# Expert stage: output biases of node blocks 1 to 6 moved from a GpSimd sum into per-expert Vector-engine updates

A Trainium2 kernel in raw Bass, reviewed for correctness before it was run.

## The reference

~~~python
import numpy as np
import jax
import jax.numpy as jnp
def _softmax(x, axis=-1):
    return jax.nn.softmax(x, axis=axis)
def _gelu(x):
    return jax.nn.gelu(x, approximate=True)
def _silu(x):
    return jax.nn.silu(x)
def _sigmoid(x):
    return jax.nn.sigmoid(x)
def _layernorm(x, axis=-1, eps=1e-05):
    m = jnp.mean(x, axis=axis, keepdims=True)
    v = jnp.var(x, axis=axis, keepdims=True)
    return (x - m) / jnp.sqrt(v + eps)
def _scatter_add(tgt, idx, src, axis=0):
    return tgt.at[idx].add(src)
def _segment_sum(src, seg, n):
    return jax.ops.segment_sum(src, seg, n)
kernel_name = 'mk_gps_d1_gnn_r8_ccc980'
def setup_inputs(seed: int=0):
    np.random.seed(seed)
    _w = jnp.asarray
    def _rec_inputs():
        import jax
        import jax.numpy as jnp
        _gk = jax.random.key(seed)
        x = -0.0003713 + 1 * jax.random.normal(jax.random.fold_in(_gk, 1), (6250, 256), jnp.float32)
        src = jax.random.randint(jax.random.fold_in(_gk, 2), (200000,), 0, 6250, jnp.int32)
        dst = jnp.minimum((6250 * jax.random.uniform(jax.random.fold_in(_gk, 3), (200000,)) ** 2.0).astype(jnp.int32), 49999)
        _o = jnp.argsort(dst, stable=True)
        src = src[_o]
        dst = dst[_o]
        return (x, src, dst)
    x, src, dst = _rec_inputs()
    def _L0_gnn_setup():
        import jax, jax.numpy as jnp
        import numpy as np
        N_NODES = 6250
        N_EDGES = 100000
        IN_DIM = 256
        N_HEADS = 4
        HEAD_DIM = 64
        NEG_SLOPE = 0.2
        def _gat_conv(x, edge_index, W, att_src, att_dst):
            n = x.shape[0]
            loops = jnp.arange(n, dtype=edge_index.dtype)
            src = jnp.concatenate([edge_index[0], loops])
            dst = jnp.concatenate([edge_index[1], loops])
            xp = (x @ W).reshape(n, N_HEADS, HEAD_DIM)
            a_src = jnp.einsum('nhc,hc->nh', xp, att_src)
            a_dst = jnp.einsum('nhc,hc->nh', xp, att_dst)
            e = jax.nn.leaky_relu(a_src[src] + a_dst[dst], NEG_SLOPE)
            e_max = jax.ops.segment_max(e, dst, num_segments=n)
            e_exp = jnp.exp(e - e_max[dst])
            denom = jax.ops.segment_sum(e_exp, dst, num_segments=n)
            alpha = e_exp / denom[dst]
            out = jax.ops.segment_sum(alpha[:, :, None] * xp[src], dst, num_segments=n)
            return out.reshape(n, N_HEADS * HEAD_DIM)
        key = jax.random.key(seed)
        k1, k2, k3, k4, k5 = jax.random.split(key, 5)
        x = jax.random.normal(k1, (N_NODES, IN_DIM), dtype=jnp.float32)
        edge_index = jax.random.randint(k2, (2, N_EDGES), 0, N_NODES, dtype=jnp.int64)
        w_scale = (2.0 / (IN_DIM + N_HEADS * HEAD_DIM)) ** 0.5
        W = jax.random.normal(k3, (IN_DIM, N_HEADS * HEAD_DIM), dtype=jnp.float32) * w_scale
        a_scale = (2.0 / (1 + HEAD_DIM)) ** 0.5
        att_src = jax.random.normal(k4, (N_HEADS, HEAD_DIM), dtype=jnp.float32) * a_scale
        att_dst = jax.random.normal(k5, (N_HEADS, HEAD_DIM), dtype=jnp.float32) * a_scale
        return {'x': x, 'edge_index': edge_index, 'W': W, 'att_src': att_src, 'att_dst': att_dst}
    _L0_gnn_all = _L0_gnn_setup()
    _L0_gnn_in = {k: v for k, v in _L0_gnn_all.items() if k in ('W', 'att_src', 'att_dst')}
    del _L0_gnn_all
    def _L0_mix_setup():
        import math
        import jax, jax.numpy as jnp
        import numpy as np
        EPS_DIV = 1e-07
        EPS_NORM = 1e-12
        def _l2_normalize(x, axis):
            n = jnp.sqrt(jnp.sum(x * x, axis=axis, keepdims=True))
            return x / jnp.maximum(n, EPS_NORM)
        key = jax.random.key(seed)
        ks = jax.random.split(key, 5)
        b, N, C = (8, 512, 256)
        x = jax.random.normal(ks[0], (b, N, C), dtype=jnp.float32)
        W_qkv = jax.random.normal(ks[1], (C, 3 * C), dtype=jnp.float32) * (1.0 / math.sqrt(C))
        b_qkv = jax.random.normal(ks[2], (3 * C,), dtype=jnp.float32) * 0.02
        W_out = jax.random.normal(ks[3], (C, C), dtype=jnp.float32) * (1.0 / math.sqrt(C))
        b_out = jax.random.normal(ks[4], (C,), dtype=jnp.float32) * 0.02
        return {'x': x, 'W_qkv': W_qkv, 'b_qkv': b_qkv, 'W_out': W_out, 'b_out': b_out}
    _L0_mix_all = _L0_mix_setup()
    _L0_mix_in = {k: v for k, v in _L0_mix_all.items() if k in ('W_qkv', 'b_qkv', 'W_out', 'b_out')}
    del _L0_mix_all
    def _L0_ffn_setup():
        import jax, jax.numpy as jnp
        import numpy as np
        BN_EPS = 0.001
        def _bn(h, g, b, m, v):
            return g * (h - m) * jax.lax.rsqrt(v + BN_EPS) + b
        key = jax.random.key(seed)
        ks = jax.random.split(key, 8)
        B, F, Df = (256, 64, 256)
        E, H, D = (8, 256, 256)
        s1 = 1.0 / np.sqrt(Df)
        s2 = 1.0 / np.sqrt(H)
        return {'x': jax.random.normal(ks[0], (B, F, Df), jnp.float32), 'Wr': jax.random.normal(ks[1], (Df, E), jnp.float32) * s1, 'br': jnp.zeros((E,), jnp.float32), 'W1': jax.random.normal(ks[2], (E, Df, H), jnp.float32) * s1, 'b1': jnp.zeros((E, H), jnp.float32), 'g1': jnp.ones((E, H), jnp.float32), 'be1': jnp.zeros((E, H), jnp.float32), 'm1': jnp.zeros((E, H), jnp.float32), 'v1': jnp.ones((E, H), jnp.float32), 'W2': jax.random.normal(ks[3], (E, H, H), jnp.float32) * s2, 'b2': jnp.zeros((E, H), jnp.float32), 'g2': jnp.ones((E, H), jnp.float32), 'be2': jnp.zeros((E, H), jnp.float32), 'm2': jnp.zeros((E, H), jnp.float32), 'v2': jnp.ones((E, H), jnp.float32), 'Wo': jax.random.normal(ks[4], (E, H, D), jnp.float32) * s2, 'bo': jnp.zeros((E, D), jnp.float32)}
    _L0_ffn_all = _L0_ffn_setup()
    _L0_ffn_in = {k: v for k, v in _L0_ffn_all.items() if k in ('Wr', 'br', 'W1', 'b1', 'g1', 'be1', 'm1', 'v1', 'W2', 'b2', 'g2', 'be2', 'm2', 'v2', 'Wo', 'bo')}
    del _L0_ffn_all
    return {'x': x, 'src': src, 'dst': dst, 'L0_gnn_W': _L0_gnn_in['W'], 'L0_gnn_att_src': _L0_gnn_in['att_src'], 'L0_gnn_att_dst': _L0_gnn_in['att_dst'], 'L0_mix_W_qkv': _L0_mix_in['W_qkv'], 'L0_mix_b_qkv': _L0_mix_in['b_qkv'], 'L0_mix_W_out': _L0_mix_in['W_out'], 'L0_mix_b_out': _L0_mix_in['b_out'], 'L0_ffn_Wr': _L0_ffn_in['Wr'], 'L0_ffn_br': _L0_ffn_in['br'], 'L0_ffn_W1': _L0_ffn_in['W1'], 'L0_ffn_b1': _L0_ffn_in['b1'], 'L0_ffn_g1': _L0_ffn_in['g1'], 'L0_ffn_be1': _L0_ffn_in['be1'], 'L0_ffn_m1': _L0_ffn_in['m1'], 'L0_ffn_v1': _L0_ffn_in['v1'], 'L0_ffn_W2': _L0_ffn_in['W2'], 'L0_ffn_b2': _L0_ffn_in['b2'], 'L0_ffn_g2': _L0_ffn_in['g2'], 'L0_ffn_be2': _L0_ffn_in['be2'], 'L0_ffn_m2': _L0_ffn_in['m2'], 'L0_ffn_v2': _L0_ffn_in['v2'], 'L0_ffn_Wo': _L0_ffn_in['Wo'], 'L0_ffn_bo': _L0_ffn_in['bo']}
def reference(x, src, dst, L0_gnn_W, L0_gnn_att_src, L0_gnn_att_dst, L0_mix_W_qkv, L0_mix_b_qkv, L0_mix_W_out, L0_mix_b_out, L0_ffn_Wr, L0_ffn_br, L0_ffn_W1, L0_ffn_b1, L0_ffn_g1, L0_ffn_be1, L0_ffn_m1, L0_ffn_v1, L0_ffn_W2, L0_ffn_b2, L0_ffn_g2, L0_ffn_be2, L0_ffn_m2, L0_ffn_v2, L0_ffn_Wo, L0_ffn_bo):
    import jax
    import jax.numpy as jnp
    def _L0_gnn_ref(x, edge_index, W, att_src, att_dst):
        import jax, jax.numpy as jnp
        import numpy as np
        N_NODES = 6250
        N_EDGES = 100000
        IN_DIM = 256
        N_HEADS = 4
        HEAD_DIM = 64
        NEG_SLOPE = 0.2
        def _gat_conv(x, edge_index, W, att_src, att_dst):
            n = x.shape[0]
            loops = jnp.arange(n, dtype=edge_index.dtype)
            src = jnp.concatenate([edge_index[0], loops])
            dst = jnp.concatenate([edge_index[1], loops])
            xp = (x @ W).reshape(n, N_HEADS, HEAD_DIM)
            a_src = jnp.einsum('nhc,hc->nh', xp, att_src)
            a_dst = jnp.einsum('nhc,hc->nh', xp, att_dst)
            e = jax.nn.leaky_relu(a_src[src] + a_dst[dst], NEG_SLOPE)
            e_max = jax.ops.segment_max(e, dst, num_segments=n)
            e_exp = jnp.exp(e - e_max[dst])
            denom = jax.ops.segment_sum(e_exp, dst, num_segments=n)
            alpha = e_exp / denom[dst]
            out = jax.ops.segment_sum(alpha[:, :, None] * xp[src], dst, num_segments=n)
            return out.reshape(n, N_HEADS * HEAD_DIM)
        y = _gat_conv(x, edge_index, W, att_src, att_dst)
        return jax.nn.relu(y)
    def _L0_mix_ref(x, W_qkv, b_qkv, W_out, b_out):
        import math
        import jax, jax.numpy as jnp
        import numpy as np
        EPS_DIV = 1e-07
        EPS_NORM = 1e-12
        def _l2_normalize(x, axis):
            n = jnp.sqrt(jnp.sum(x * x, axis=axis, keepdims=True))
            return x / jnp.maximum(n, EPS_NORM)
        b, N, C = x.shape
        qkv = x @ W_qkv + b_qkv
        q, k, v = jnp.split(qkv, 3, axis=2)
        q = q - jnp.mean(q, axis=2, keepdims=True)
        k = k - jnp.mean(k, axis=2, keepdims=True)
        q2 = q * q
        k2 = k * k
        q2s = jnp.sum(q2, axis=2, keepdims=True)
        k2s = jnp.sum(k2, axis=2, keepdims=True)
        k2 = _l2_normalize(k2 / (k2s + EPS_DIV), axis=-2)
        q2 = _l2_normalize(q2 / (q2s + EPS_DIV), axis=-1)
        kv = jnp.einsum('bnc,bnd->bcd', k2, v)
        t2 = jnp.einsum('bnc,bcd->bnd', q2, kv) / math.sqrt(N)
        attn = v + t2
        return attn @ W_out + b_out
    def _L0_ffn_ref(x, Wr, br, W1, b1, g1, be1, m1, v1, W2, b2, g2, be2, m2, v2, Wo, bo):
        import jax, jax.numpy as jnp
        import numpy as np
        BN_EPS = 0.001
        def _bn(h, g, b, m, v):
            return g * (h - m) * jax.lax.rsqrt(v + BN_EPS) + b
        feat = jnp.mean(x, axis=0)
        w = jax.nn.softmax(feat @ Wr + br, axis=-1)
        h = jnp.einsum('bfd,edh->bfeh', x, W1) + b1
        h = jax.nn.relu(_bn(h, g1, be1, m1, v1))
        h = jnp.einsum('bfeh,ehk->bfek', h, W2) + b2
        h = jax.nn.relu(_bn(h, g2, be2, m2, v2))
        y = jnp.einsum('bfeh,ehd->bfed', h, Wo) + bo
        return jnp.einsum('bfed,fe->bfd', y, w)
    edge_index = jnp.stack([src, dst])
    xn = _layernorm(x, axis=-1)
    x = x + _L0_gnn_ref(xn, edge_index, L0_gnn_W, L0_gnn_att_src, L0_gnn_att_dst) + _L0_mix_ref(xn[None], L0_mix_W_qkv, L0_mix_b_qkv, L0_mix_W_out, L0_mix_b_out)[0]
    x = x + _L0_ffn_ref(_layernorm(x, axis=-1)[None], L0_ffn_Wr, L0_ffn_br, L0_ffn_W1, L0_ffn_b1, L0_ffn_g1, L0_ffn_be1, L0_ffn_m1, L0_ffn_v1, L0_ffn_W2, L0_ffn_b2, L0_ffn_g2, L0_ffn_be2, L0_ffn_m2, L0_ffn_v2, L0_ffn_Wo, L0_ffn_bo)[0]
    return x
_drawn_inputs = setup_inputs
def setup_inputs(seed=0):
    import zlib
    import numpy as np
    out = dict(_drawn_inputs(seed))
    spreads = {'L0_ffn_br': (0.0, 0.318),
     'L0_ffn_b1': (0.0, 0.449),
     'L0_ffn_g1': (1.0, 0.2),
     'L0_ffn_be1': (0.0, 0.455),
     'L0_ffn_m1': (0.0, 0.442),
     'L0_ffn_v1': (1.0, 0.6),
     'L0_ffn_b2': (0.0, 0.32),
     'L0_ffn_g2': (1.0, 0.2),
     'L0_ffn_be2': (0.0, 0.336),
     'L0_ffn_m2': (0.0, 0.332),
     'L0_ffn_v2': (1.0, 0.6),
     'L0_ffn_bo': (0.0, 0.1)}
    factors = {'L0_mix_b_out': 4.111}
    for name, (base, spread) in spreads.items():
        noise = np.random.default_rng([zlib.crc32(name.encode()), seed]).standard_normal(out[name].shape)
        drawn = base * np.exp(spread * noise) if base else spread * noise
        out[name] = jnp.asarray(drawn.astype(out[name].dtype))
    for name, factor in factors.items():
        out[name] = (out[name] * factor).astype(out[name].dtype)
    return out
~~~

## The kernel before

This version passed the check below.

Parts that the change does not touch are left out, as marked.

~~~python
from contextlib import ExitStack
import numpy as np
import concourse.bass as bass
from concourse import mybir
ALU = mybir.AluOpType
ACT = mybir.ActivationFunctionType
AX = mybir.AxisListType.X
F32 = mybir.dt.float32
BF16 = mybir.dt.bfloat16
I32 = mybir.dt.int32
I16 = mybir.dt.int16
P = 128
N, D = 6250, 256
HEADS, HD = 4, 64
NB = -(-N // P)
NPAD = NB * P
EDGES = 200000
CH = 4
GE = CH * P
NG = -(-EDGES // GE)
NX = NB - 1
SV = 8
NS = -(-(NG + NX) // SV)
NVT = 448
VT = NVT // P + 1
NGP = NG + 1
IT = -(-NGP * CH // P)
LROWS = NVT
ROWS = max(NGP, IT * P * P // GE)
RING, PACE = 16, 2
IDX = 9
XB, PB = 3, 4
NODST = 7000
BIG = 1.0e34
HC = HD + 1
RW = HEADS * HC
TW = RW + HEADS
AW = RW + 2 * HEADS
MW = 2 * D + 2
E, LN_EPS, BN_EPS, DIV_EPS, NORM_EPS = 8, 1e-5, 1e-3, 1e-7, 1e-12
IB = 7
NI = NB // IB
IN_ = IB * P
HN = IN_ // 2
SLOPE = 0.2
ONE = 1
KP = -(-NB // 2)
PRE = 4
FIN = KP - PRE
C_ID, C_IOTA, C_VALID, C_BOUND, C_THR, C_W = 0, P, 2 * P, 2 * P + NB, 2 * P + NB + 1, 2 * P + NB + 2
# ... lines 51 to 57 left out
class Mem:
# ... lines 59 to 61 left out
    def sb(self, name, shape, dt=F32):
        return self.ctx.enter_context(self.nc.sbuf_tensor(name, shape, dt))
    def ps(self, name, shape, dt=F32):
        return self.ctx.enter_context(self.nc.psum_tensor(name, shape, dt))
    def sem(self, name):
        Mem.sems.append(self.nc.alloc_semaphore(name=name))
# ... lines 68 to 95 left out
def prepare(nc, io, dr, K):
    with ExitStack() as ctx:
        m = Mem(nc, ctx)
        W = Given(m, io, K)
# ... lines 100 to 516 left out
ATTEND_COUNTS = """
# ... lines 518 to 523 left out
def attend(nc, io, dr, K):
    with ExitStack() as ctx:
        m = Mem(nc, ctx)
        xg = K.xg
        OCT = 8
# ... lines 529 to 551 left out
        NM = 3 * HEADS + 1
        FF, FM = CH * HEADS * SV, CH * HEADS * SV + SV * NM
# ... lines 554 to 581 left out
        YV = CH - 1
# ... lines 583 to 607 left out
        FREE = (NS - 1)
        assert FREE * SV - NX >= NG + 1 - RING // 2
        with nc.Block() as block:
# ... lines 611 to 973 left out
            def _(dve):
# ... lines 975 to 1006 left out
                def body(q, i, n):
# ... lines 1008 to 1027 left out
                    dve.tensor_tensor(parts[0].rearrange("p v j h -> p h v j"), kept, bc(last, 1, HEADS), ALU.mult).then_inc(tp1_d, 1)
                    dve.tensor_tensor(tails[:, 0].rearrange("p v j h -> p h v j"), kept, bc(last, 1, HEADS), ALU.mult).then_inc(tail_d, 1)
                    dve.wait_ge(tp1_d, ONE + n(1) + 1)
                    dve.wait_ge(tail_d, ONE + n(2) + 2)
# ... lines 1032 to 1049 left out
                    dve.tensor_tensor(sv_[:].rearrange("p (h v) -> p h v", v=SV), hv(zz[:, 2, :], 0),
                                      bc(gone[:], 1, HEADS), ALU.add).then_inc(sv_d, 1)
                    dve.wait_ge(sv_d, ONE + n(1) + 1)
                    dve.tensor_tensor(sv_[:], sv_[:], st[:, S1:S1 + flat], ALU.max).then_inc(mx_d, 1)
# ... lines 1054 to 1095 left out
                    dve.wait_ge(s3_d, ONE + n(1) + 1)
                    dve.tensor_scalar(sc[:], sc[:], 0.0, None, ALU.min).then_inc(s4_d, 1)
                    dve.wait_ge(fo_d, ONE + n(1) + 1)
                    dve.tensor_copy(fo_v, fo[:]).then_inc(fov_d, 1)
# ... lines 1100 to 1104 left out
                    for v in range(last_visit + 1):
                        if v < last_visit:
                            dve.wait_ge(py_d, ONE + seen(n(1)) + max(v - 1, 0))
                            dve.tensor_tensor(y[v % 2][:, 0:YV].rearrange("p j (h c) -> p j h c", c=HC),
                                              xg[:, bass.ds(slot[v], 1), 0:YV, 0:RW].rearrange("p o j (h c) -> p (o j) h c", c=HC),
                                              bc(w_v[:, v * CH:v * CH + YV, :], 3, HC), ALU.mult).then_inc(y_d, 1)
                        if v == 1 and n(1) < NS - 1:
                            after = visits(following(q, i, n)[2])
# ... lines 1113 to 1138 left out
                def first_scales():
                    dve.wait_ge(first_in, 16)
                    dve.tensor_tensor(small[:, 0, :], rstd[:, 0:IB], rstd[:, 0:IB], ALU.mult).then_inc(fq1_d, 1)
                    dve.wait_ge(fq1_d, ONE + 1)
                    dve.tensor_tensor(small[:, 3, :].unsqueeze(2), K.t7[:, :, D:D + 1], small[:, 0, :].unsqueeze(2), ALU.mult).then_inc(fq1_d, 1)
                    dve.wait_ge(fq1_d, ONE + 2)
                    dve.tensor_scalar(small[:, 3, :], small[:, 3, :], DIV_EPS, None, ALU.add).then_inc(fq1_d, 1)
# ... lines 1146 to 1159 left out
                def first_bases(lo, hi):
                    for j in range(lo, hi):
                        dve.scalar_tensor_tensor(K.yb[0][:, j, :], K.t7[:, j, 0:D], small[:, 5, j:j + 1], K.t7[:, j, D + 2:MW],
                                                 ALU.mult, ALU.add).then_inc(base_d, 1)
                def bias(p):
                    n = width(p)
                    dve.wait_ge(k_d, ONE + p + 1)
                    bank = first_bank(p) if p < PRE else ps_q
                    for k in range(n):
                        at = bank[:, k * D:(k + 1) * D]
                        biased = dve.scalar_tensor_tensor(at, at, rstd[:, 2 * p + k:2 * p + k + 1], K.bk[:], ALU.mult, ALU.add)
                    biased.then_inc(kb_d, 1)
                def scales(p):
                    n = width(p)
# ... lines 1174 to 1198 left out
                def values():
# ... lines 1200 to 1212 left out
                    last.then_inc(kvs_d, 1)
                def split(k, src, n):
                    part = [pair[:, t, k * HEADS:(k + 1) * HEADS, :].rearrange("p h v -> p (h v)") for t in range(3)]
                    rest, done = pair_rest[:, k, :], 8 if k == 0 else 4
# ... lines 1217 to 1225 left out
                def scale(v, blk, n):
                    dve.wait_ge(acc_d, ONE + seen(n(1)) + v)
                    dve.tensor_tensor(sums(blk), sums(blk), bc(hv(fo_v, 0)[:, :, v], 2, HC), ALU.mult).then_inc(sc_d, 1)
                def add_up(v, blk, n):
                    dve.wait_ge(sc_d, ONE + seen(n(1)) + (v + 1))
                    dve.wait_ge(py_d, ONE + seen(n(1)) + (v + 1))
                    dve.tensor_tensor(sums(blk), sums(blk), ps_y[v % 2][:, 0:RW].rearrange("p (h c) -> p h c", c=HC), ALU.add).then_inc(acc_d, 1)
                ahead = {}
                for _ in visits(lambda k: 0):
                    pass
                shift(lambda k: 0)
                bias(0)
                scales(0)
                for p in range(PRE):
                    if p + 1 < PRE:
                        bias(p + 1)
                        scales(p + 1)
                    build(p, 0, 0)
                    columns(p)
                    sums_up(p)
                steps(body)
EXPERT_COUNTS = """
    node_products node_reads hidden_products hidden_done expert_products expert_added
    q_small q_root
    z_based den_done gat_done z_done stats_done_e aggr_done_e var_done_e std_done_e
    rstd_done_e zn_done zt_done lg_done lg_max lg_less lg_exp lg_sum lg_rec wts_done biased settled_e stored
    half_var half_std half_rstd logits turned block_products first_copied joined weight_sums input_sums bias_summed""".split()
def experts(nc, io, dr, K):
    with ExitStack() as ctx:
        m = Mem(nc, ctx)
        w1 = m.sb("w1", [P, 2, E, D])
        w2 = m.sb("w2", [P, 2, E, D])
        wo = m.sb("wo", [P, 2, E, D])
        h1, h2, zt, yb, x7, q7, t7 = K.h1, K.h2, K.zt, K.yb, K.x7, K.q7, K.t7
        bo = m.sb("bo", [P, E, D])
        wts = [m.sb(f"wts{q}", [P, IB, E]) for q in range(2)]
        lg = m.sb("lg", [P, IB, E])
        small = m.sb("small", [P, 10, IB])
        den = m.sb("den", [P, IB, HEADS])
        stats = m.sb("stats_e", [P, IB, 6])
        mv = m.sb("mv_e", [P, IB, 2])
        ps_y = [m.ps(f"ps_ye{i}", [P, 512]) for i in range(2)]
        ps_n = [m.ps(f"ps_n{i}", [P, 512]) for i in range(2)]
        w_in = [m.sem(f"experts_in{e}") for e in range(E)]
        bo_in, mix_in, out_d = m.sem("bo_in"), m.sem("mix_in"), m.sem("out_stored")
        wr_in, blocks_in = m.sem("router_rows_in"), m.sem("blocks_in")
        QD = P // 4
        zr = q7.rearrange("p j c -> p (j c)")
        zr_at = zr.rearrange("p (k i c) -> p k i c", i=4, c=QD)
        x7_at = x7.rearrange("p k j (i c) -> p (k j) i c", c=QD)
        S = K.exp
        HALF = (IB + 1) // 2
        NPR = 2 * IB
        HB = 8
        BP = 7
        JOINS = 5
        LATER_BANK = (3, 1, 0, 2)
        spent = K.acc[:].rearrange("p b a -> p (b a)")
        S1, S2, S4 = (spent[:, k * E * P:(k + 1) * E * P].rearrange("p (e n) -> p e n", n=P) for k in range(3))
        assert 3 * E * P <= 12 * AW and 12 * AW + HN <= 2 * IB * AW
        t_sums = m.sb("t_sums", [P, 2, HN])
        T1, T2, T4 = t_sums[:, 0, :], t_sums[:, 1, :], spent[:, 12 * AW:12 * AW + HN]
        first_product = K.kvw[:].rearrange("p k c -> p (k c)")[:, 0:HN]
        slots = K.h1_and_more
        ps_hs = m.ps("ps_h", [P, 4, 512])
        ps_h = [ps_hs[:, k, :] for k in range(4)]
        mix_room = t7.rearrange("p j c -> p (j c)")
        bsum, bpart = (mix_room[:, k * IB * D:(k + 1) * IB * D].rearrange("p (j c) -> p j c", c=D) for k in range(2))
        def w1_at(kh, mh):
            return w1[:, kh, :, mh * P:(mh + 1) * P]
        def zt_at(q, kh, half):
            return zt[q][:, kh, half * HN:(half + 1) * HN]
        def unit(e, t):
            return t(E) + e
        def in_blocks(u):
            return u - E
        def products_before(u):
            return u * HB if u < E else E * HB + in_blocks(u) * (HB // 2)
        FIRST_BIAS = {1: (0,), 3: (1,), 4: (2,), 5: (3,), 6: (4, 5, 6, 7)}
        def biased_before(u):
            if u < E:
                return IB * sum(len(FIRST_BIAS.get(k, ())) for k in range(u))
            return E * IB + (u // E if u % E == E - 1 else u // E - 1)
        def stages(eng, node, expert):
            for g in range(NI):
                q, more = g % 2, g + 1 < NI
                t = lambda c, g=g: g * c
                for e in range(E):
                    expert(e, q, t)
                    if more:
                        node(e, 1 - q, lambda c: t(c) + c, t)
        with nc.Block() as block:
            @block.sync
            def _(sp):
                def mix_rows(g):
                    sp.dma_start(t7[:], dr["mix"][g * IN_:(g + 1) * IN_, :].rearrange("(j p) c -> p j c", p=P)).then_inc(mix_in, 16)
                def node(k, q, t, before):
                    if k == 0 and before(1) == 0:
                        sp.wait_ge(S["z_done"], ONE + IB)
                        mix_rows(1)
                    elif k == 3:
                        sp.wait_ge(S["zn_done"], ONE + t(IB) + IB)
                        for i in range(4):
                            for d in range(4):
                                sp.dma_start(zr_at[d * QD:(d + 1) * QD, :, i, :], x7_at[i * QD:(i + 1) * QD, :, d, :]).then_inc(blocks_in, 16)
                def expert(e, q, t):
                    if e == E - 1:
                        last = t(1) == NI - 1
                        if t(1) + 2 < NI:
                            sp.wait_ge(S["z_done"], ONE + t(IB) + 2 * IB)
                            sp.wait_ge(S["biased"], ONE + E * IB + t(1))
                            mix_rows(t(1) + 2)
                        for lo, hi in ((0, HALF), (HALF, IB)) if last else ((0, IB),):
                            sp.wait_ge(S["expert_added"], ONE + t(E * IB) + (E - 1) * IB + hi)
                            sp.dma_start(io["out"][t(IN_) + lo * P:t(IN_) + hi * P, :].rearrange("(j p) c -> p j c", p=P),
                                         yb[q][:, lo:hi, :]).then_inc(out_d, 16)
                        if not last:
                            sp.wait_ge(out_d, t(16) + 16)
                            sp.sem_inc(S["stored"], 1)
                for e in range(E):
                    for dst, name in ((w1, "w1"), (w2, "w2"), (wo, "wo")):
                        sp.dma_start(dst[:, :, e, :], io[name][:, :, e, :]).then_inc(w_in[e], 16)
                    if e == 1:
                        sp.dma_start(bo[:].rearrange("p e d -> p (e d)"),
                                     io["b_o"].rearrange("e d -> (e d)").partition_broadcast(P)).then_inc(bo_in, 16)
                for e in range(E):
                    sp.dma_start(K.wrt[e], io["w_rt"][e].partition_broadcast(P)).then_inc(wr_in, 16)
                stages(sp, node, expert)
                sp.wait_ge(out_d, 16 * (NI + 1))
            @block.tensor
            def _(pe):
                ident = K.cst[:, C_ID:C_ID + P]
                def node(k, q, t, before):
                    pass
                def router(q):
                    for j in range(IB):
                        pe.wait_ge(S["node_reads"], ONE + (IB + j if j == 0 else IB + j - 1))
                        for kh in range(2):
                            mm = pe.matmul(ps_n[(IB + j) % 2][:, 0:E], zt[q][:, kh, j * P:(j + 1) * P], K.wr[:, kh, :], start=(kh == 0), stop=(kh == 1))
                        mm.then_inc(S["node_products"], 1)
                def turns(q, t, lo, hi):
                    for j in range(lo, hi):
                        pe.wait_ge(S["node_reads"], ONE + t(NPR) + (j if j == 0 else j - 1))
                        pe.wait_ge(S["zn_done"], ONE + t(IB) + (j + 1))
                        for kh in range(2):
                            mm = pe.transpose(ps_n[j % 2][:, kh * P:(kh + 1) * P], x7[:, kh, j, :], ident)
                        mm.then_inc(S["node_products"], 1)
                def expert(e, q, t):
# ... lines 1374 to 1381 left out
                    for layer in range(2):
                        wl, src = ((w1, zt[q]), (w2, h1))[layer]
                        for half in range(2):
                            if first and layer == 0:
                                if half == 1:
                                    turns(q, t, HALF, IB)
                                pe.wait_ge(S["node_reads"], ONE + (IB if half else HALF))
                            for mh in range(2):
                                g = layer * 4 + half * 2 + mh
# ... lines 1391 to 1401 left out
                def tiles(u, lo, hi):
                    for j in range(lo, hi):
                        if j in (0, HN // P):
                            pe.wait_ge(S["hidden_done"], ONE + u * HB + (4 + 6 + (2 if j else 0)))
                        pe.wait_ge(S["expert_added"], ONE + u * IB + max(j - 1, 0))
                        for kh in range(2):
                            mm = pe.matmul(ps_y[j % 2][:, 0:D], h2[:, kh, j * P:(j + 1) * P], wo[:, kh, u % E, :],
                                           start=(kh == 0), stop=(kh == 1))
                        mm.then_inc(S["expert_products"], 1)
                def in_seven(e, q, t):
                    u = unit(e, t)
                    s = in_blocks(u)
                    def block(bank, weights, nodes):
                        pe.matmul(ps_h[bank][:, 0:HN], weights, nodes, start=True, stop=True).then_inc(S["block_products"], 1)
                    if e == 0:
                        pe.wait_ge(S["turned"], ONE + t(1))
                        pe.wait_ge(S["weight_sums"], ONE + 4)
                        pe.wait_ge(S["input_sums"], ONE + t(4))
                    pe.wait_ge(S["hidden_done"], ONE + u * HB + 3)
                    block(0, w1[:, 0, e, 0:P], zt_at(q, 0, 0))
# ... lines 1422 to 1425 left out
                    tiles(u - 1, 0, 2)
                    pe.wait_ge(S["first_copied"], ONE + s + 1)
                    block(0, S1[:, e, :], T1)
                    pe.wait_ge(S["joined"], ONE + JOINS * s + 1)
                    block(1, w1[:, 1, e, P:2 * P], T4)
                    tiles(u - 1, 2, 4)
# ... lines 1432 to 1446 left out
            def _(act):
# ... lines 1448 to 1452 left out
                def roots(k, t):
                    if k == 0:
                        act.wait_ge(mix_in, t(16))
                        act.activation(small[:, 2, :].unsqueeze(2), t7[:, :, D + 1:D + 2], ACT.Sqrt).then_inc(S["q_root"], 1)
                    elif k == 3:
                        act.wait_ge(S["var_done_e"], ONE + t(1))
                        act.activation(small[:, 9, :], small[:, 8, :], ACT.Sqrt).then_inc(S["std_done_e"], 1)
                def node(k, q, t, before):
                    if before(1) == 0:
                        roots(k, t)
                def turned(q, t, lo, hi):
                    for j in range(lo, hi):
                        product(3, j, t)
                        act.copy(zt[q][:, :, j * P:(j + 1) * P], ps_n[j % 2][:, 0:D].rearrange("p (k n) -> p k n", n=P)).then_inc(S["node_reads"], 1)
                def expert(e, q, t):
# ... lines 1468 to 1472 left out
                    if first:
                        for k, at in enumerate((slice(0, HALF), slice(HALF, IB))):
                            act.wait_ge(S["half_var"], ONE + k + 1)
                            act.activation(small[:, 9, at], small[:, 8, at], ACT.Sqrt).then_inc(S["half_std"], 1)
                            if k == 0:
                                turned(q, t, 0, HALF)
# ... lines 1479 to 1491 left out
                def in_seven(e, q, t):
                    u = unit(e, t)
                    s = in_blocks(u)
                    def relu(layer, half, mh, src):
                        c = 2 * e + mh
                        act.activation((h1, h2)[layer][:, mh, half * HN:(half + 1) * HN], src, ACT.Relu,
                                       bias=K.bnb[:, layer, c:c + 1], scale=K.bns[:, layer, c:c + 1]).then_inc(S["hidden_done"], 1)
                    act.wait_ge(S["block_products"], ONE + BP * s + 1)
                    act.copy(first_product, ps_h[0][:, 0:HN]).then_inc(S["first_copied"], 1)
                    for half, mh, joins in ((0, 0, 1), (1, 1, 3), (0, 1, 4), (1, 0, 5)):
                        act.wait_ge(S["joined"], ONE + JOINS * s + joins)
                        relu(0, half, mh, h1[:, mh, half * HN:(half + 1) * HN])
                    if e == 0:
                        shares_exp(t)
                    if t(1) + 1 < NI:
                        roots(e, lambda c: t(c) + c)
                    for half in range(2):
                        for mh in range(2):
                            act.wait_ge(S["hidden_products"], ONE + products_before(u) + 2 * half + mh + 1)
                            relu(1, half, mh, ps_h[LATER_BANK[2 * half + mh]][:, 0:HN])
                stages(act, node, expert)
            @block.gpsimd
            def _(pool):
                pool.wait_ge(bo_in, 16)
                for g in range(1, NI):
                    pool.wait_ge(S["wts_done"], ONE + g + 1)
                    pool.wait_ge(S["z_done"], ONE + min(g + 2, NI) * IB)
                    for b in range(E):
                        to = bpart if b else bsum
                        if b > 0:
                            pool.wait_ge(S["bias_summed"], ONE + (g - 1) * (2 * E - 1) + 2 * b - 1)
                        pool.tensor_tensor(to, bc(bo[:, b, :], 1, IB), bc(wts[g % 2][:, :, b], 2, D), ALU.mult).then_inc(S["bias_summed"], 1)
                        if b > 0:
                            pool.wait_ge(S["bias_summed"], ONE + (g - 1) * (2 * E - 1) + 2 * b)
                            pool.tensor_tensor(bsum, bsum, bpart, ALU.add).then_inc(S["bias_summed"], 1)
            @block.vector
            def _(dve):
                def step(name, t, ins):
                    ins.then_inc(S[name], 1)
                    dve.wait_ge(S[name], ONE + t(1) + (0 if name == "rstd_done_e" else 1))
                def small_step(k, t, ins):
                    ins.then_inc(S["q_small"], 1)
                    dve.wait_ge(S["q_small"], ONE + 9 * (t(1) - 1) + k)
                def gat(j, t):
                    dve.tensor_tensor(q7[:, j, :].rearrange("p (h c) -> p h c", c=HD),
                                      K.acc[:, t(IB) + j, 0:RW].rearrange("p (h c) -> p h c", c=HC)[:, :, 0:HD],
                                      bc(den[:, j, :], 2, HD), ALU.mult).then_inc(S["gat_done"], 1)
                def shares(t):
                    at = slice(t(IB), t(IB) + IB)
                    step("den_done", t, dve.reciprocal(den[:].unsqueeze(3), K.acc[:, at, 0:RW].rearrange("p j (h c) -> p j h c", c=HC)[:, :, :, HD:HC]))
                def first_nodes(q, t):
                    shares(t)
                    def half_var(k, lo, hi):
                        dve.wait_ge(S["stats_done_e"], ONE + hi)
                        for j in range(lo, hi):
                            dve.bn_aggr(mv[:, j, :], stats[:, j, :]).then_inc(S["aggr_done_e"], 1)
                        dve.wait_ge(S["aggr_done_e"], ONE + hi)
                        dve.tensor_scalar(small[:, 8, lo:hi].unsqueeze(2), mv[:, lo:hi, 1:2], LN_EPS, None, ALU.add).then_inc(S["half_var"], 1)
                    def half_norm(k, lo, hi):
                        dve.wait_ge(S["half_std"], ONE + k + 1)
                        dve.reciprocal(small[:, 9, lo:hi], small[:, 9, lo:hi]).then_inc(S["half_rstd"], 1)
                        dve.wait_ge(S["half_rstd"], ONE + k + 1)
                        for j in range(lo, hi):
                            dve.tensor_scalar(x7[:, :, j, :], yb[q][:, j, :].rearrange("p (k c) -> p k c", c=P), mv[:, j, 0:1], small[:, 9, j:j + 1],
                                              ALU.subtract, ALU.mult).then_inc(S["zn_done"], 1)
                    for j in range(IB):
                        gat(j, t)
                        dve.wait_ge(S["gat_done"], ONE + j + 1)
                        dve.scalar_tensor_tensor(yb[q][:, j, :], q7[:, j, :], 0.0, yb[q][:, j, :], ALU.max, ALU.add).then_inc(S["z_done"], 1)
                        dve.wait_ge(S["z_done"], ONE + j + 1)
                        dve.bn_stats(stats[:, j, :], yb[q][:, j, :]).then_inc(S["stats_done_e"], 1)
                        if j == HALF - 1:
                            half_var(0, 0, HALF)
# ... lines 1565 to 1568 left out
                def node(k, q, t, before):
# ... lines 1570 to 1586 left out
                    elif k == 2:
                        yield from rows_of(q, t, HALF, IB)
                        dve.wait_ge(S["z_done"], ONE + t(IB) + IB)
                        dve.bn_stats(stats[:, IB - 1, :], yb[q][:, IB - 1, :]).then_inc(S["stats_done_e"], 1)
                        dve.wait_ge(S["stats_done_e"], ONE + t(IB) + IB)
                        settle(dve, S["settled_e"])
# ... lines 1593 to 1609 left out
                    elif k == 5:
                        yield from logits(t, 23, 35)
                        dve.wait_ge(blocks_in, 256 * t(1))
                        dve.transpose(zt[q].rearrange("p k n -> p (k n)"), zr).then_inc(S["turned"], 1)
                        yield
                    elif k == 6:
                        yield from logits(t, 35, 49)
                        if t(1) == 1:
                            for name in range(E):
                                dve.wait_ge(w_in[name], 48)
                            dve.tensor_tensor(S1, w1_at(0, 1), w1_at(1, 1), ALU.add).then_inc(S["weight_sums"], 1)
                            dve.wait_ge(S["weight_sums"], ONE + 1)
                            dve.tensor_tensor(S2, S1, w1_at(0, 0), ALU.subtract).then_inc(S["weight_sums"], 1)
                            dve.wait_ge(S["weight_sums"], ONE + 2)
                            dve.tensor_tensor(S4, w1_at(1, 0), S2, ALU.subtract).then_inc(S["weight_sums"], 1)
                    elif k == 7:
                        if t(1) == 1:
                            dve.wait_ge(S["hidden_products"], ONE + (E - 1) * HB + 4)
                            dve.tensor_tensor(w1_at(0, 1), w1_at(0, 0), w1_at(0, 1), ALU.subtract).then_inc(S["weight_sums"], 1)
                        else:
                            dve.wait_ge(S["block_products"], ONE + BP * in_blocks(t(E)))
                        dve.wait_ge(S["turned"], ONE + t(1))
                        dve.tensor_tensor(T1, zt_at(q, 0, 1), zt_at(q, 0, 0), ALU.subtract).then_inc(S["input_sums"], 1)
                        dve.wait_ge(S["input_sums"], ONE + (t(1) - 1) * 4 + 1)
                        dve.tensor_tensor(T2, zt_at(q, 1, 1), T1, ALU.subtract).then_inc(S["input_sums"], 1)
                        dve.tensor_tensor(zt_at(q, 0, 1), zt_at(q, 1, 1), zt_at(q, 0, 1), ALU.subtract).then_inc(S["input_sums"], 1)
                        dve.wait_ge(S["input_sums"], ONE + (t(1) - 1) * 4 + 3)
                        dve.tensor_tensor(T4, zt_at(q, 1, 0), T2, ALU.subtract).then_inc(S["input_sums"], 1)
                        yield
                        yield from logits(t, 49, E * IB)
                        dve.wait_ge(S["logits"], ONE + (t(1) - 1) * (E * IB + 1) + E * IB)
                        dve.tensor_tensor(lg[:], lg[:], bc(K.br[:], 1, IB), ALU.add).then_inc(S["logits"], 1)
                        dve.wait_ge(S["logits"], ONE + (t(1) - 1) * (E * IB + 1) + E * IB + 1)
                        less_max(t)
                def rows_of(q, t, lo, hi):
                    for j in range(lo, hi):
# ... lines 1646 to 1649 left out
                        dve.wait_ge(S["gat_done"], ONE + t(IB) + (j + 1))
                        dve.scalar_tensor_tensor(yb[q][:, j, :], q7[:, j, :], 0.0, yb[q][:, j, :], ALU.max, ALU.add).then_inc(S["z_done"], 1)
                        if j > 0:
                            dve.bn_stats(stats[:, j - 1, :], yb[q][:, j - 1, :]).then_inc(S["stats_done_e"], 1)
                        yield
                def logits(t, lo, hi):
                    for k in range(lo, hi):
                        j, e = divmod(k, E)
                        if k >= 4:
                            dve.wait_ge(S["logits"], ONE + (t(1) - 1) * (E * IB + 1) + k - 3)
                        dve.scalar_tensor_tensor(ps_n[k % 2][:, k // 2 % 2 * D:(k // 2 % 2 + 1) * D].rearrange("p (k c) -> p k c", c=P),
                                                 x7[:, :, j, :], 1.0, K.wrt[e].rearrange("p (k c) -> p k c", c=P), ALU.mult, ALU.mult,
                                                 accum_out=lg[:, j, e:e + 1]).then_inc(S["logits"], 1)
                        yield
                def less_max(t):
                    step("lg_max", t, dve.tensor_reduce(small[:, 3, :], lg[:], AX, ALU.max))
                    dve.tensor_tensor(lg[:], lg[:], bc(small[:, 3, :], 2, E), ALU.subtract).then_inc(S["lg_less"], 1)
                def weights(q, t):
                    dve.wait_ge(S["lg_exp"], ONE + t(1) + 1)
                    step("lg_sum", t, dve.tensor_reduce(small[:, 4, :], lg[:], AX, ALU.add))
                    step("lg_rec", t, dve.reciprocal(small[:, 6, :], small[:, 4, :]))
                    dve.tensor_tensor(wts[q][:], lg[:], bc(small[:, 6, :], 2, E), ALU.mult).then_inc(S["wts_done"], 1)
                def first_weights(q, t):
                    for j in range(IB):
                        dve.wait_ge(S["node_products"], ONE + IB + j + 1)
                        dve.tensor_tensor(lg[:, j, :], ps_n[(IB + j) % 2][:, 0:E], K.br[:], ALU.add).then_inc(S["node_reads"], 1)
                    dve.wait_ge(S["node_reads"], ONE + 2 * IB)
                    less_max(t)
                    weights(q, t)
                def bias(b, q, t):
                    dve.wait_ge(bo_in, 16)
                    dve.wait_ge(S["biased"], ONE + t(E * IB) + b * IB)
                    for j in range(IB):
                        dve.scalar_tensor_tensor(yb[q][:, j, :], bo[:, b, :], wts[q][:, j, b:b + 1], yb[q][:, j, :],
                                                 ALU.mult, ALU.add).then_inc(S["biased"], 1)
                def adds(u, lo, hi):
                    q, e = u // E % 2, u % E
                    if lo == 0:
                        dve.wait_ge(S["z_done"], ONE + u // E * IB + IB)
                        dve.wait_ge(S["wts_done"], ONE + u // E + 1)
                        dve.wait_ge(S["biased"], ONE + biased_before(u))
                        dve.wait_ge(S["expert_added"], ONE + u * IB)
                    for j in range(lo, hi):
                        dve.wait_ge(S["expert_products"], ONE + u * IB + j + 1)
                        dve.scalar_tensor_tensor(yb[q][:, j, :], ps_y[j % 2][:, 0:D], wts[q][:, j, e:e + 1], yb[q][:, j, :],
                                                 ALU.mult, ALU.add).then_inc(S["expert_added"], 1)
                def biased_sum(q, t):
                    dve.wait_ge(S["bias_summed"], ONE + t(2 * E - 1))
                    dve.wait_ge(S["expert_added"], ONE + t(E * IB) + (E - 1) * IB)
                    dve.tensor_tensor(yb[q][:], yb[q][:], bsum, ALU.add).then_inc(S["biased"], 1)
                def in_seven(e, q, t):
                    u = unit(e, t)
                    s = in_blocks(u)
                    work = node(e, 1 - q, lambda c: t(c) + c, t) if t(1) + 1 < NI else iter(())
                    def join(k, products, into, banks, other):
                        dve.wait_ge(S["block_products"], ONE + BP * s + products)
                        dve.wait_ge(S["joined"], ONE + JOINS * s + k - 1)
                        dve.tensor_tensor(into, banks, other, ALU.add).then_inc(S["joined"], 1)
                    dve.wait_ge(S["first_copied"], ONE + s + 1)
                    join(1, 3, slots[:, 0:5:4, :], ps_hs[:, 1:3, 0:HN], bc(first_product, 1, 2))
                    join(2, 4, slots[:, 5, :], ps_h[3][:, 0:HN], slots[:, 4, :])
                    adds(u - 1, 0, 2)
                    join(3, 5, slots[:, 1:4:2, :], bc(ps_h[0][:, 0:HN], 1, 2), slots[:, 4:6, :])
                    join(4, 6, slots[:, 2, :], ps_h[1][:, 0:HN], slots[:, 5, :])
                    adds(u - 1, 2, 4)
                    join(5, 7, slots[:, 1, :], ps_h[2][:, 0:HN], slots[:, 1, :])
                    adds(u - 1, 4, IB)
                    if e == 0:
                        weights(q, t)
                    if e == E - 1:
                        biased_sum(q, t)
                    for _ in work:
                        pass
                    if u == NI * E - 1:
                        adds(u, 0, IB)
                def expert(e, q, t):
                    if t(1) > 0:
                        in_seven(e, q, t)
                        return
                    if e == 0:
                        first_nodes(q, t)
                        first_weights(q, t)
                    u = unit(e, t)
                    if e < E - 1:
                        adds(u, 0, IB)
                        if FIRST_BIAS.get(e, ()):
                            dve.wait_ge(S["expert_added"], ONE + (u + 1) * IB)
                        for b in FIRST_BIAS.get(e, ()):
                            bias(b, q, t)
                def node_first(k, q, t, before):
                    if before(1) == 0:
                        for _ in node(k, q, t, before):
                            pass
                stages(dve, node_first, expert)
def graph_layer(nc, io):
    with ExitStack() as ctx:
        m = Mem(nc, ctx)
        Mem.sems = []
        dr = {"dst": nc.dram_tensor("list_dst", [LROWS, GE], I32).ap(),
              "table": nc.dram_tensor("edge_table", [NPAD, TW], F32).ap(),
              "bq": nc.dram_tensor("bq_row", [D], F32).ap(),
              "mix": nc.dram_tensor("mix_rows", [NPAD, MW], F32).ap()}
        class K:
            cst = m.sb("cst", [P, C_W])
            cstb = m.sb("cstb", [P, 2 * P], BF16)
            acc = m.sb("acc", [P, NB, AW])
            wq, wvo = (m.sb(n, [P, 2, D]) for n in ("wq", "wvo"))
            kvw = m.sb("kvw", [P, 2, D + 1])
            cb = m.sb("cb", [P, D])
# ... lines 1759 to 1796 left out
def kernel(**inputs):
# ... lines 1798 to 1831 left out
    io = {k: nc.dram_tensor(f"in_{k}", v.shape, mybir.dt.from_np(v.dtype), kind="ExternalInput").ap()
          for k, v in given.items()}
    io["out"] = nc.dram_tensor("out_x", (NPAD, D), F32, kind="ExternalOutput").ap()
# ... lines 1835 to 1838 left out
~~~

## The change

The change removes the GpSimd block that summed the eight weighted expert output biases into `bsum` for every node block after the first, and the single Vector add that folded the sum into `yb`. The Vector engine now applies each bias itself with the existing `bias` helper, spread over the expert steps by a new table `LATER_BIAS`, as `FIRST_BIAS` already does for block 0. `biased_before` is rewritten to count the new increments. `t7` no longer holds partial sums, so the prefetch of the mix rows need not wait for `biased`.

~~~diff
--- before.py
+++ after.py
@@ -1248,9 +1248,9 @@
     node_products node_reads hidden_products hidden_done expert_products expert_added
     q_small q_root
     z_based den_done gat_done z_done stats_done_e aggr_done_e var_done_e std_done_e
     rstd_done_e zn_done zt_done lg_done lg_max lg_less lg_exp lg_sum lg_rec wts_done biased settled_e stored
-    half_var half_std half_rstd logits turned block_products first_copied joined weight_sums input_sums bias_summed""".split()
+    half_var half_std half_rstd logits turned block_products first_copied joined weight_sums input_sums""".split()
 def experts(nc, io, dr, K):
     with ExitStack() as ctx:
         m = Mem(nc, ctx)
         w1 = m.sb("w1", [P, 2, E, D])
@@ -1288,10 +1288,8 @@
         first_product = K.kvw[:].rearrange("p k c -> p (k c)")[:, 0:HN]
         slots = K.h1_and_more
         ps_hs = m.ps("ps_h", [P, 4, 512])
         ps_h = [ps_hs[:, k, :] for k in range(4)]
-        mix_room = t7.rearrange("p j c -> p (j c)")
-        bsum, bpart = (mix_room[:, k * IB * D:(k + 1) * IB * D].rearrange("p (j c) -> p j c", c=D) for k in range(2))
         def w1_at(kh, mh):
             return w1[:, kh, :, mh * P:(mh + 1) * P]
         def zt_at(q, kh, half):
             return zt[q][:, kh, half * HN:(half + 1) * HN]
@@ -1301,12 +1299,16 @@
             return u - E
         def products_before(u):
             return u * HB if u < E else E * HB + in_blocks(u) * (HB // 2)
         FIRST_BIAS = {1: (0,), 3: (1,), 4: (2,), 5: (3,), 6: (4, 5, 6, 7)}
+        LATER_BIAS = {0: (0, 1), 1: (2,), 2: (3,), 3: (4,), 5: (5,), 6: (6,), 7: (7,)}
         def biased_before(u):
-            if u < E:
-                return IB * sum(len(FIRST_BIAS.get(k, ())) for k in range(u))
-            return E * IB + (u // E if u % E == E - 1 else u // E - 1)
+            g, e = divmod(u, E)
+            if g == 0:
+                return IB * sum(len(biases(0, k)) for k in range(e))
+            return IB * (g * E + sum(len(biases(g, k)) for k in range(E if e == E - 1 else e + 1)))
+        def biases(g, e):
+            return (FIRST_BIAS if g == 0 else LATER_BIAS).get(e, ())
         def stages(eng, node, expert):
             for g in range(NI):
                 q, more = g % 2, g + 1 < NI
                 t = lambda c, g=g: g * c
@@ -1332,9 +1334,8 @@
                     if e == E - 1:
                         last = t(1) == NI - 1
                         if t(1) + 2 < NI:
                             sp.wait_ge(S["z_done"], ONE + t(IB) + 2 * IB)
-                            sp.wait_ge(S["biased"], ONE + E * IB + t(1))
                             mix_rows(t(1) + 2)
                         for lo, hi in ((0, HALF), (HALF, IB)) if last else ((0, IB),):
                             sp.wait_ge(S["expert_added"], ONE + t(E * IB) + (E - 1) * IB + hi)
                             sp.dma_start(io["out"][t(IN_) + lo * P:t(IN_) + hi * P, :].rearrange("(j p) c -> p j c", p=P),
@@ -1509,22 +1510,8 @@
                         for mh in range(2):
                             act.wait_ge(S["hidden_products"], ONE + products_before(u) + 2 * half + mh + 1)
                             relu(1, half, mh, ps_h[LATER_BANK[2 * half + mh]][:, 0:HN])
                 stages(act, node, expert)
-            @block.gpsimd
-            def _(pool):
-                pool.wait_ge(bo_in, 16)
-                for g in range(1, NI):
-                    pool.wait_ge(S["wts_done"], ONE + g + 1)
-                    pool.wait_ge(S["z_done"], ONE + min(g + 2, NI) * IB)
-                    for b in range(E):
-                        to = bpart if b else bsum
-                        if b > 0:
-                            pool.wait_ge(S["bias_summed"], ONE + (g - 1) * (2 * E - 1) + 2 * b - 1)
-                        pool.tensor_tensor(to, bc(bo[:, b, :], 1, IB), bc(wts[g % 2][:, :, b], 2, D), ALU.mult).then_inc(S["bias_summed"], 1)
-                        if b > 0:
-                            pool.wait_ge(S["bias_summed"], ONE + (g - 1) * (2 * E - 1) + 2 * b)
-                            pool.tensor_tensor(bsum, bsum, bpart, ALU.add).then_inc(S["bias_summed"], 1)
             @block.vector
             def _(dve):
                 def step(name, t, ins):
                     ins.then_inc(S[name], 1)
@@ -1692,12 +1679,8 @@
                     for j in range(lo, hi):
                         dve.wait_ge(S["expert_products"], ONE + u * IB + j + 1)
                         dve.scalar_tensor_tensor(yb[q][:, j, :], ps_y[j % 2][:, 0:D], wts[q][:, j, e:e + 1], yb[q][:, j, :],
                                                  ALU.mult, ALU.add).then_inc(S["expert_added"], 1)
-                def biased_sum(q, t):
-                    dve.wait_ge(S["bias_summed"], ONE + t(2 * E - 1))
-                    dve.wait_ge(S["expert_added"], ONE + t(E * IB) + (E - 1) * IB)
-                    dve.tensor_tensor(yb[q][:], yb[q][:], bsum, ALU.add).then_inc(S["biased"], 1)
                 def in_seven(e, q, t):
                     u = unit(e, t)
                     s = in_blocks(u)
                     work = node(e, 1 - q, lambda c: t(c) + c, t) if t(1) + 1 < NI else iter(())
@@ -1715,12 +1698,13 @@
                     join(5, 7, slots[:, 1, :], ps_h[2][:, 0:HN], slots[:, 1, :])
                     adds(u - 1, 4, IB)
                     if e == 0:
                         weights(q, t)
-                    if e == E - 1:
-                        biased_sum(q, t)
                     for _ in work:
                         pass
+                    dve.wait_ge(S["expert_added"], ONE + u * IB)
+                    for b in biases(t(1), e):
+                        bias(b, q, t)
                     if u == NI * E - 1:
                         adds(u, 0, IB)
                 def expert(e, q, t):
                     if t(1) > 0:
@@ -1731,11 +1715,11 @@
                         first_weights(q, t)
                     u = unit(e, t)
                     if e < E - 1:
                         adds(u, 0, IB)
-                        if FIRST_BIAS.get(e, ()):
+                        if biases(0, e):
                             dve.wait_ge(S["expert_added"], ONE + (u + 1) * IB)
-                        for b in FIRST_BIAS.get(e, ()):
+                        for b in biases(0, e):
                             bias(b, q, t)
                 def node_first(k, q, t, before):
                     if before(1) == 0:
                         for _ in node(k, q, t, before):
~~~

## The check

The check is the build for the chip, then a run in the instruction-level simulator with its race detector on. The run must end, and the outputs must be finite and agree with the reference within bounds. The ways it can end:

A. it passes
B. a data race: two accesses to the same memory (SBUF, PSUM or DRAM) that nothing orders, a PSUM bank conflict among them
C. a semaphore race: a wait that different increments can meet, or an increment or clear that is not ordered with a wait and can change what the wait sees
D. deadlock or hang: instructions wait on each other for ever, whether the build finds the cycle, the simulator stops, or the run times out
E. NaN or inf turns up in an output or on the way
F. wrong values: finite, but they differ from the reference by more than the check allows
G. a read of memory that was never written or still holds another tile's data, or an access out of bounds
H. the build refuses the kernel: no space, an operand or instruction that the hardware rules do not allow, or a check of the builder such as low-precision accumulation
I. the chip stops the program with an error

## The review, before the run

**Counts of `biased`.** `FIRST_BIAS` and `LATER_BIAS` each name biases 0 to 7 once and in order. Each block therefore adds E·IB = 56, and the wait `ONE + t(E * IB) + b * IB` in `bias` matches. `adds(u - 1, ...)` runs inside `in_seven(e)`, after the biases of steps 0 to e-1. For that unit `biased_before` gives `IB * (g * E + ...)` over those same steps. At e = 1 of block 1 it gives 7·(8+2) = 70, and 56+14 have been issued. For the last unit of block 0 it gives 56. The final `adds(u, 0, IB)` follows bias 7. No wait exceeds what has been issued earlier, so no deadlock is visible.

**`yb[q]`.** The new `dve.wait_ge(S["expert_added"], ONE + u * IB)` orders a step's biases after the previous expert's adds. `adds` waits on `biased` before it writes again. Consecutive biases wait on each other. At e = 0 the z rows were already waited for in node step 2 of the previous block. The store waits for the last `expert_added`, which follows every bias. All safe.

**`t7`.** Dropping the SP wait on `biased` is sound. `bsum` and `bpart` no longer live there, and the remaining `z_done` wait follows the readers of the mix rows.

**Leftovers.** `bias_summed`, `biased_sum` and `mix_room` have no visible user left. No PSUM bank changes hands. `bias` waits for `bo_in`. Shapes are those block 0 already uses, and only the addition order changes numerically.

**`wts[q]`.** This is the place that deserves the least trust. `weights(q, t)` ends with `dve.tensor_tensor(wts[q][:], ...).then_inc(S["wts_done"], 1)` and does not wait. The removed GpSimd code waited on `wts_done`, and `adds` still does. `bias` waits only on `bo_in` and `biased`, yet it reads `wts[q][:, j, b:b + 1]` as a per-partition scalar.

In block 0 this is harmless, because `adds(0, ...)` waits on `wts_done` before the first bias at e = 1. In later blocks `LATER_BIAS[0] = (0, 1)` puts two biases in the same step as `weights`. The `adds` of that step belongs to the previous block's last expert. It was issued before `weights` and waited only for that block's `wts_done`.

In blocks 1 to 5 the `work` generator runs in between. Its first step very likely contains `small_step` calls, which wait on Vector instructions issued after the `wts` write. In-order completion would then cover the write.

In block 6, `t(1) + 1 < NI` is 7 < 7, which is false, so `work` is `iter(())`. The Vector stream at e = 0 is then:

- write `wts[0]`, incrementing `wts_done` to ONE+7
- wait `expert_added >= ONE + 48*7`, met by adds issued before the write
- wait `bo_in >= 16`, long met
- wait `biased >= ONE + 336`, met by block 5's biases
- read `wts[0][:, 0, 0:1]`

No wait is tied to the write. The Trainium skill's "VectorE: DVE Perf Modes" page says the drain between Vector instructions does not make a same-engine read-after-write safe. It reports a [P,1] scalar operand read stale where a `tensor_reduce` was the producer and no semaphore stood between.

The rest of the kernel guards such pairs throughout: `step` waits after each statistic, `rows_of` lags `bn_stats` by one row, and `logits` waits even for its scratch slots. That suggests the race detector does not accept program order alone. Bias 1 waits for bias 0 and is therefore covered, so the exposed reads are those of bias 0 in block 6.

Chances: A 8%, B 86%, C 2%, D 1%, E 0.5%, F 1.5%, G 0.5%, H 0.5%, I 0%.

Forecast: B

## The result

The version failed with a data race.

~~~text
RaceCondition: Single-core race (core 0)
READ(wts0) without proper synchronization with prior op WRITE(wts0) which is DVE instruction #6406, but this READ is only synchronized with DVE instructions through #6405.
Prior Instruction I-76689 : DVE TensorTensor wait:S[s_lg_rec]>=8 out=[dt.float32@wts0_set:[[56, 128], [1, 56]]] in=[dt.float32@lg_set:[[56, 128], [1, 56]], dt.float32@small_set+42:[[70, 128], [1, 7], [0, 8]]] op=AluOpType.mult  update:S[s_wts_done]++1
Current Instruction I-76693 : DVE TensorScalarPtr wait:S[s_biased]>=337 out=[dt.float32@xg_set+9714:[[16896, 128], [1, 256]]] in=[dt.float32@bo_set:[[2048, 128], [1, 256]], dt.float32@wts0_set:[[56, 128], [1, 1]], dt.float32@xg_set+9714:[[16896, 128], [1, 256]]] op0=AluOpType.mult reverse0=False op1=AluOpType.add reverse1=False apply_transpose=False is_tensor_scalar_addr=False is_scalar_tensor_tensor=True is_tensor_tensor_scan=False negate_second_output=False  update:S[s_biased]++1
~~~

## The repair

A later version passed the same check. Against the failing version:

~~~diff
--- before.py
+++ after.py
@@ -1696,18 +1696,20 @@
                     join(4, 6, slots[:, 2, :], ps_h[1][:, 0:HN], slots[:, 5, :])
                     adds(u - 1, 2, 4)
                     join(5, 7, slots[:, 1, :], ps_h[2][:, 0:HN], slots[:, 1, :])
                     adds(u - 1, 4, IB)
                     if e == 0:
                         weights(q, t)
                     for _ in work:
                         pass
                     dve.wait_ge(S["expert_added"], ONE + u * IB)
+                    dve.wait_ge(S["wts_done"], ONE + t(1) + 1)
+                    dve.wait_ge(S["z_done"], ONE + t(IB) + IB)
                     for b in biases(t(1), e):
                         bias(b, q, t)
                     if u == NI * E - 1:
                         adds(u, 0, IB)
                 def expert(e, q, t):
                     if t(1) > 0:
                         in_seven(e, q, t)
                         return
                     if e == 0:
~~~

## Why

**The lines.** `weights(q, t)` ends with

`dve.tensor_tensor(wts[q][:], lg[:], bc(small[:, 6, :], 2, E), ALU.mult).then_inc(S["wts_done"], 1)`

It signals `wts_done` but does not wait for it. The change lets `bias(b, q, t)` run in the same step for blocks after the first. `bias` reads `wts[q][:, j, b:b + 1]` as its per-partition scalar, and it waits only on `bo_in` and `biased`. The wait added by the change, `dve.wait_ge(S["expert_added"], ONE + u * IB)`, orders the accumulation in `yb`, not the weights.

**Which trip.** The write waits for `s_lg_rec` at 8. That is `ONE + t(1) + 1` with `ONE = 1`, so the block is 6, the last. The read waits for `s_biased` at 337, which is `ONE + t(E * IB) + b * IB` = 1 + 336 + 0, so it is bias 0. Its `wts0` operand carries no offset, which is row j = 0. The step is e = 0, since `LATER_BIAS[0]` is `(0, 1)`.

**Order of events in that step.**

1. The reciprocal increments `lg_rec`, and the queue waits for it. That covers Vector instructions through #6405.
2. The weights product, #6406, writes `wts0` and raises `wts_done` to 8.
3. `work` is `iter(())`, because `t(1) + 1 < NI` is 7 < 7. No node work runs.
4. `expert_added >= 337`, `bo_in >= 16` and `biased >= 337` are all satisfied by work older than #6406.
5. Bias 0 reads `wts0`.

Nothing in step 4 depends on #6406. The tool therefore counts the read as synchronized through #6405, exactly one instruction short.

The other rows of bias 0 in that block have the same gap, since no wait stands between rows. Bias 1 waits for bias 0's increments, which follow #6406, so it is covered.

**Why it passed before.** The GpSimd loop waited on `wts_done` before each block's sums. After block 0, the Vector-engine code shown read `wts` only in `adds`, which waits on `wts_done` too. Block 0 is safe in both versions, because `adds` for expert 0 runs before the first bias at e = 1.

**The repair.** The line that removes the fault is

`dve.wait_ge(S["wts_done"], ONE + t(1) + 1)`

In block 6 it asks for 8, the value #6406 itself produces. The wait is tied to the write's completion, so it cures the ordering and does not merely quiet the check. At later steps of a block it is already met.

`dve.wait_ge(S["z_done"], ONE + t(IB) + IB)` cannot remove this fault. Block 6's z rows were finished during block 5, before #6406. It mirrors the wait in `adds`, and node step 2 already makes the same wait for those rows on the same queue.

**Not settled.** No run tried either repair line alone, so the split rests on the arithmetic and on the message naming only `wts0` as the racing buffer. The tool reported block 6 and no earlier block. In blocks 1 to 5 some wait inside the node work presumably covers the write, but the start of that work is in omitted lines.

## On a chip

Possibly harmful: the Trainium skill's "VectorE: DVE Perf Modes" page measures that a `[P,1]` statistic written by `tensor_reduce` and read as the next instruction's scalar operand, with no semaphore between, comes back stale. Here row j = 0 of bias 0 is the next Vector-engine instruction after the write, and a stale `wts0` would hold block 4's weights. The producer here is a `tensor_tensor`, the element read is the first of the 56 it writes (the page's copy case was stale only in the last columns), and already-met waits stand in between, so the exact effect is an inference, not run on a chip.

## The review in hindsight

The review forecast B and named the buffer, the block, the bias and the missing wait; the message confirms the first three, and the repair adds the wait. The deciding step was following `work` into the last trip: "In block 6, `t(1) + 1 < NI` is 7 < 7, which is false, so `work` is `iter(())`." It then listed every wait left in the queue and checked with numbers that each was met by work older than the write.

Its statement that blocks 1 to 5 "very likely" pass through `small_step` waits was a guess about omitted lines, marked as one. The report naming block 6 is consistent with it.

## What to carry to other kernels

When work moves from one engine to another, list every semaphore the old code waited on and find each one again in the new place, or show why it is no longer needed. Here the wait on `wts_done` went out with the GpSimd block. Program order on the Vector engine does not replace such a wait: the race detector rejected a read whose waits stopped one instruction short of the write, and the skill's Vector page measures a stale scalar operand where a `tensor_reduce` was the producer. Trace the last trip of a loop separately, since work that is skipped there can take away the waits that covered a pair by accident.
